# A change to a kernel

A Trainium2 kernel in raw Bass for eight cores. Each change is traced through the code before it is run; then its result is given, and at the end why.

## The inputs

The reference program's inputs, by name, type and shape, before any split over the cores:

~~~text
L0_attn_x: float32 [16, 2048, 1024]
L0_attn_W_r: float32 [1024, 1024]
L0_attn_W_k: float32 [1024, 1024]
L0_attn_W_v: float32 [1024, 1024]
L0_attn_W_w: float32 [1024, 1024]
L0_attn_W_o: float32 [1024, 1024]
L0_attn_u: float32 [16, 64]
L0_attn_tm_r: float32 [1024]
L0_attn_tm_k: float32 [1024]
L0_attn_tm_v: float32 [1024]
L0_attn_tm_w: float32 [1024]
L0_attn_ln_w: float32 [64]
L0_attn_ln_b: float32 [64]
L0_ffn_w_gate: float32 [4096, 1024]
L0_ffn_w_up: float32 [4096, 1024]
L0_ffn_w_down: float32 [1024, 4096]
~~~

## The kernel

This version passes the check below. Parts that the changes do not touch are left out, as marked.

~~~python
import contextlib
import numpy as np
import ml_dtypes
import concourse.bass as bass
import concourse.mybir as mybir
from concourse.bass_utils import run_bass_kernel_spmd
F32 = mybir.dt.float32
F16 = mybir.dt.float16
BF16 = mybir.dt.bfloat16
F8 = mybir.dt.float8e4
AF = mybir.ActivationFunctionType
ALU = mybir.AluOpType
AX = mybir.AxisListType
BQ, T, D, H, DH = 2, 2048, 1024, 16, 64
FF = 4096
NT = 16
SEQ = 8
NG = 32
EPS = 1e-5
RND = 1536.0
C4 = float(np.exp(1e-4))
MIXI = {"w": 0, "r": 1, "k": 2, "v": 3}
NCHUNK = 96
NSTG = 4
NNEG = 2
SUM_TILES = [14, 14, 14, 14, 14, 14, 12]
QNT_TILES = [12, 12, 12, 12, 12, 12, 12, 12]
Q0 = len(SUM_TILES)
LAG = 2
def build():
    nc = bass.Bass("TRN2", target_bir_lowering=False, dynamic_dma_scratch_size=2048)
    ext = lambda n, s, d=F32: nc.dram_tensor(n, s, d, kind="ExternalInput").ap()
    scr = lambda n, s, d: nc.dram_tensor(n, s, d, kind="Internal").ap()
    x_h = ext("x", [BQ * T, D])
    wf_h = {k: ext("w%st" % k, [D, D]) for k in "wrkvo"}
    wg_h, wu_h, wd_h = ext("wgt", [D, FF]), ext("wut", [D, FF]), ext("wdt", [FF, D])
    cf_h = ext("cf", [128, 306])
    cb_h = ext("cb", [128, 322], BF16)
    out_h = nc.dram_tensor("out", [BQ * T, D], F32, kind="ExternalOutput").ap()
    g8_h, u8_h, d8_h = scr("g8", [D, FF], F8), scr("u8", [D, FF], F8), scr("d8", [FF, D], F8)
    x1_h = scr("x1", [BQ * T, D], F32)
    es = contextlib.ExitStack()
    with es:
        def alloc(stack, name, shape, d):
            return stack.enter_context(nc.sbuf_tensor(name, shape, d))
        S = lambda name: es.enter_context(nc.semaphore(name))
        cf = alloc(es, "cf_s", [128, 306], F32)
        cb = alloc(es, "cb_s", [128, 322], BF16)
        wsc = alloc(es, "wsc", [128, 16], F32)
        acc = alloc(es, "acc", [128, NCHUNK], F32)
        ones, cmat, tm, up = cf[:, 0:128], cf[:, 128:258], cf[:, 258:290], cf[:, 290:298]
        lnw, lnb, eps_c, c4_c = [cf[:, 298 + i:299 + i] for i in range(4)]
        one_c = cf[:, 0:1]
        ident, bones = cb[:, 0:128], cb[:, 128:256]
        mstr, hsel = cb[:, 256:320], cb[:, 320:322]
        with contextlib.ExitStack() as ea:
            A = lambda n, s, d: alloc(ea, n, s, d)
            W = {k: A("W" + k, [128, 8, 1024], BF16) for k in "wrkvo"}
            xT = A("xT", [128, 8, 272], BF16)
            dx = A("dx", [128, 8, 256], BF16)
            mixb = [A("mix%d" % i, [128, 8, 256], BF16) for i in range(3)]
            lp = A("lp", [128, 2, 1024], F32)
            e1 = [A("e1_%d" % i, [128, 512], F32) for i in range(2)]
            e2 = [A("e2_%d" % i, [128, 8, 65], F32) for i in range(2)]
            ekb = [A("ek%d" % i, [128, 512], F32) for i in range(2)]
            xin = [A("xin%d" % i, [128, 1024], F32) for i in range(2)]
            xln = [A("xln%d" % i, [128, 1024], BF16) for i in range(2)]
            stg = [A("stg%d" % i, [128, 1024], F32) for i in range(NSTG)]
            neg = [A("neg%d" % i, [128, 1024], BF16) for i in range(NNEG)]
            q8 = [A("q8_%d" % i, [128, 1024], F8) for i in range(2)]
            rr = [A("rr%d" % i, [128, 8, 256], F32) for i in range(2)]
            rt = A("rt", [128, 8, 256], BF16)
            kt = A("kt", [128, 8, 256], BF16)
            re = [A("re%d" % i, [128, 2, 256], BF16) for i in range(2)]
            vv = A("vv", [128, 2, 1024], BF16)
            vb = A("vb", [128, 2, 1024], BF16)
            ktT = A("ktT", [128, 8, 2, 128], BF16)
            sf = [A("sf%d" % i, [128, 1024], BF16) for i in range(2)]
            st = [A("st%d" % i, [128, 512], BF16) for i in range(2)]
            st32 = A("st32", [128, 512], F32)
            osq = [A("osq%d" % i, [128, 512], BF16) for i in range(2)]
            rstd = A("rstd", [128, 512], F32)
            tt = A("tt", [128, 512], F32)
            on = A("on", [128, 8, 256], BF16)
            xr = [A("xres%d" % i, [128, 1024], F32) for i in range(2)]
            bS = A("bS", [128, 32], F32)
            hinv = A("hinv", [128, 32], F32)
            ftr = A("ftr", [128, 8, 4], F32)
            bst = A("bst", [128, 2, 12], F32)
            mv = A("mv", [128, 2, 2], F32)
            rsd = A("rsd", [128, 2], F32)
            nb = A("nb", [128, 2], F32)
            vsum = A("vsum", [128, 2, 16], F32)
        with contextlib.ExitStack() as eb:
            B = lambda n, s, d: alloc(eb, n, s, d)
            wg = B("wg_s", [128, 8, FF], F8)
            wu = B("wu_s", [128, 8, FF], F8)
            wd = B("wd_s", [128, 32, D], F8)
            x1 = [B("x1_%d" % i, [128, 1024], F32) for i in range(4)]
            hh = B("hh", [128, 1024], F32)
            hq = B("hq", [128, 1024], F16)
            hqb = B("hqb", [128, 1024], BF16)
            hqT = [B("hqT%d" % i, [128, 8, 128], BF16) for i in range(2)]
# ... lines 104 to 113 left out
            gu = [B("gu%d" % i, [128, FF], F32) for i in range(2)]
            gq = B("gq", [128, FF], F16)
            gqb = B("gqb", [128, FF], BF16)
            gqT = B("gqT", [128, 32, 128], BF16)
            sil = [B("sil%d" % i, [128, 512], F32) for i in range(2)]
        ps = es.enter_context(nc.psum_tensor("ps", [128, 4096], F32))
        def bank(b, k=1):
            return ps[:, b * 512:(b + k) * 512]
        q_c = [S("q_const%d" % i) for i in range(2)]
        q_W = {k: S("q_W" + k) for k in "wrko"}
        q_stg = [S("q_stg%d" % i) for i in range(NSTG)]
        q_xin = [S("q_xin%d" % i) for i in range(2)]
        q_T = [S("q_T%d" % i) for i in range(2)]
# ... lines 127 to 131 left out
        q_x1 = [S("q_x1_%d" % i) for i in range(4)]
        q_out = [S("q_out%d" % i) for i in range(4)]
        s_lnr, s_xln, s_w, s_l, s_re, s_rr, s_E, s_ek, s_v, s_sq, s_rstd, s_abs = [
            S("s_" + k) for k in ("lnr", "xln", "w", "l", "re", "rr", "E", "ek", "v", "sq",
                                  "rstd", "abs")]
        v_lnst, v_nb, v_col, v_mix, v_kt, v_ak, v_b, v_st, v_mask, v_t1, v_on, v_x1 = [
            S("v_" + k) for k in ("lnst", "nb", "col", "mix", "kt", "ak", "b", "st", "mask",
                                  "t1", "on", "x1")]
        v_wv, v_abs, v_acc, v_thr, v_q8 = [S("v_" + k) for k in ("wv", "abs", "acc", "thr", "q8")]
        v_vb, g_neg = S("v_vb"), S("g_neg")
        p_w, p_r, p_args, p_k, p_b, p_v, p_o, p_sc, p_kv, p_far, p_av, p_var, p_wsum = [
            S("p_" + k) for k in ("w", "r", "args", "k", "b", "v", "o", "sc", "kv", "far",
                                  "av", "var", "wsum")]
        p_of = {"w": p_w, "r": p_r, "k": p_k, "v": p_v}
        (s_ln2, s_h, s_sil) = [S("s_" + k) for k in ("ln2", "h", "sil")]
        v_st2, v_nb2, v_gu, v_out = [S("v_" + k) for k in ("st2", "nb2", "gu", "out")]
        p_gate, p_up, p_dn = [S("p_" + k) for k in ("gate", "up", "dn")]
        v_gqb, v_hqb = S("v_gqb"), S("v_hqb")
        q_gT, q_hT = S("q_gT"), S("q_hT")
        def block(h, i):
            return h[(i // 4) * 128:(i // 4 + 1) * 128, (i % 4) * 1024:(i % 4 + 1) * 1024]
        def chunk_src(i):
            j, r = i // 32, i % 32
            return rows(wd_h, r) if j == 2 else block((wg_h, wu_h)[j], r)
        def chunk_dst(i):
            j, r = i // 32, i % 32
            return rows(d8_h, r) if j == 2 else block((g8_h, u8_h)[j], r)
        def rows(h, g):
            return h[g * 128:(g + 1) * 128, :]
        def mixbuf(kind, m):
            return mixb[(4 * m + MIXI[kind]) % 3]
        def wide(w):
            return w.rearrange("(k p) o -> p k o", p=128)
        def sum_range(n):
            a = sum(SUM_TILES[:max(n, 0)])
            return range(a, a + (SUM_TILES[n] if 0 <= n < Q0 else 0))
        def qnt_count(n):
            return QNT_TILES[n - Q0] if Q0 <= n < Q0 + len(QNT_TILES) else 0
        blk = es.enter_context(nc.Block())
        @blk.sync
        def _(sy):
            for i, (dst, src) in enumerate(((cf, cf_h), (cb, cb_h))):
                sy.dma_start(out=dst[:], in_=src).then_inc(q_c[i], 16)
            def load_x(m):
                for g in range(2):
                    if m >= 1:
                        sy.wait_ge(s_xln, 2 * (m - 1) + g + 1)
                    sy.dma_start(out=xin[g][:], in_=rows(x_h, 2 * m + g)).then_inc(q_xin[g], 16)
            def turn_x(m):
                sy.wait_ge(v_col, m + 1)
                for g in range(2):
                    sy.wait_ge(s_xln, 2 * m + g + 1)
                    sy.dma_start_transpose(out=xT[:, :, 16 + 128 * g:144 + 128 * g],
                                           in_=xln[g][:]).then_inc(q_T[g], 16)
            def turn_kt(m):
                for h in range(2):
                    sy.wait_ge(v_kt, 4 * m + 2 * h + 2)
                    if m >= 1:
                        sy.wait_ge(p_kv, 4 * m)
                    sy.dma_start_transpose(
                        out=ktT[:, 4 * h:4 * h + 4, :, :].rearrange("p a b c -> p (a b) c"),
                        in_=kt[:, 4 * h:4 * h + 4, :].rearrange("p a b -> p (a b)")
                        ).then_inc(q_ktT[h], 16)
            def load_xres(n):
                for g in range(2):
                    if n >= 1:
                        sy.wait_ge(q_x1st[g], 16 * n)
                    sy.dma_start(out=xr[g][:], in_=rows(x_h, 2 * n + g)).then_inc(q_xres[g], 16)
            def store_x1(n):
                for g in range(2):
                    sy.wait_ge(v_x1, 4 * n + 2 * g + 2)
                    sy.dma_start(out=rows(x1_h, 2 * n + g), in_=xr[g][:]).then_inc(q_x1st[g], 16)
# ... lines 204 to 218 left out
            for i in range(2):
                sy.wait_ge(q_x1st[i], 16 * NT)
                sy.wait_ge(q_q8[i], 16 * (NCHUNK // 2))
            sy.wait_ge(v_on, 4 * NT)
            sy.wait_ge(p_o, 4 * NT)
# ... lines 224 to 227 left out
            def tr_h(g):
                sy.wait_ge(v_hqb, g + 1)
                if g >= 2:
                    sy.wait_ge(p_up, 8 * (g - 1))
                sy.dma_start_transpose(out=hqT[g % 2][:], in_=hqb[:]).then_inc(q_hT, 16)
            def tr_g(g):
                sy.wait_ge(v_gqb, g + 1)
                if g >= 1:
                    sy.wait_ge(p_dn, g)
                sy.dma_start_transpose(out=gqT[:], in_=gqb[:]).then_inc(q_gT, 16)
# ... lines 238 to 254 left out
            sy.wait_ge(v_out, NG)
            sy.dma_start(out=rows(out_h, NG - 1), in_=x1[(NG - 1) % 4][:]
                         ).then_inc(q_out[(NG - 1) % 4], 16)
            for i in range(4):
                sy.wait_ge(q_out[i], 16 * (NG // 4))
        @blk.gpsimd
        def _(gp):
            def stage(j, src):
                gp.dma_start(out=stg[j % NSTG][:], in_=src).then_inc(q_stg[j % NSTG], 16)
            def staged(j):
                gp.wait_ge(q_stg[j % NSTG], 16 * (j // NSTG + 1))
            def sum_free(i):
                if i < 0:
                    gp.wait_ge(v_wv, 8 + i + 1)
                elif i % 2:
                    gp.wait_ge(v_abs, i // 2 + 1)
                else:
                    gp.wait_ge(s_abs, i // 2 + 1)
            def cut(i):
                staged(8 + NCHUNK + i)
                if i >= NNEG:
                    gp.wait_ge(v_q8, i - NNEG + 1)
                gp.tensor_scalar(neg[i % NNEG][:], stg[i % NSTG][:],
                                 wsc[:, 3 + i // 32:4 + i // 32], None, ALU.is_lt
                                 ).then_inc(g_neg, 1)
            def put(i):
                gp.wait_ge(v_q8, i + 1)
                gp.dma_start(out=chunk_dst(i), in_=q8[i % 2][:]).then_inc(q_q8[i % 2], 16)
                if i + NSTG < NCHUNK:
                    stage(8 + NCHUNK + i + NSTG, chunk_src(i + NSTG))
            gp.dma_start(out=W["w"][:], in_=wide(wf_h["w"])).then_inc(q_W["w"], 16)
            gp.dma_start(out=W["r"][:], in_=wide(wf_h["r"])).then_inc(q_W["r"], 16)
            for c in range(NSTG):
                stage(c, rows(wf_h["v"], c))
            gp.dma_start(out=W["k"][:], in_=wide(wf_h["k"])).then_inc(q_W["k"], 16)
            for c in range(NSTG, 8):
                gp.wait_ge(v_wv, c - NSTG + 1)
                stage(c, rows(wf_h["v"], c))
            gp.dma_start(out=W["o"][:], in_=wide(wf_h["o"])).then_inc(q_W["o"], 16)
            for n in range(NT):
                for i in sum_range(n):
                    sum_free(i - NSTG)
                    stage(8 + i, chunk_src(i))
                if n == Q0:
                    for i in range(NSTG):
                        sum_free(NCHUNK - NSTG + i)
                        stage(8 + NCHUNK + i, chunk_src(i))
                    gp.wait_ge(v_thr, 1)
                a = sum(QNT_TILES[:max(n - Q0, 0)])
                for i in range(a, a + qnt_count(n)):
                    cut(i)
                    if i >= LAG:
                        put(i - LAG)
                if n + 1 == Q0 + len(QNT_TILES):
                    for i in range(NCHUNK - LAG, NCHUNK):
                        put(i)
        @blk.scalar
        def _(sc):
            sums = [0]
            def sum_chunk(n):
                i = sums[0]
                if i in sum_range(n):
                    sc.wait_ge(q_stg[i % NSTG], 16 * ((8 + i) // NSTG + 1))
                    sc.activation(stg[i % NSTG][:], stg[i % NSTG][:], AF.Abs,
                                  accum_out=acc[:, i:i + 1]).then_inc(s_abs, 1)
                    sums[0] += 2
            def ln_rstd(m):
                sc.wait_ge(v_lnst, m + 1)
                sc.activation(rsd[:], mv[:, :, 1], AF.Ln, bias=eps_c)
                sc.drain()
                sc.activation(rsd[:], rsd[:], AF.Exp, scale=-0.5).then_inc(s_lnr, 1)
            def ln_apply(m):
                sc.wait_ge(v_nb, m + 1)
                for g in range(2):
                    if m >= 1:
                        sc.wait_ge(q_T[g], 16 * m)
                    sc.activation(xln[g][:], xin[g][:], AF.Identity, bias=nb[:, g:g + 1],
                                  scale=rsd[:, g:g + 1]).then_inc(s_xln, 1)
            def w_evac(m, u):
                g, hf = u // 2, u % 2
                sc.wait_ge(p_w, 4 * m + u + 1)
                if u == 0 and m >= 1:
                    sc.wait_ge(p_args, 8 * m)
                sc.activation(lp[:, g, hf * 512:(hf + 1) * 512], bank(u % 2), AF.Exp, scale=-1.0
                              ).then_inc(s_w, 1)
                if hf:
                    sc.drain()
                    sc.activation(lp[:, g, :], lp[:, g, :], AF.Ln, bias=c4_c, scale=C4
                                  ).then_inc(s_l, 1)
            def r_evac(m, u):
                sc.wait_ge(p_r, 4 * m + u + 1)
                if u == 0 and m >= 2:
                    sc.wait_ge(v_on, 4 * (m - 1))
                sc.activation(rr[m % 2][:, 2 * u:2 * u + 2, :].rearrange("p a b -> p (a b)"),
                              bank(u % 2), AF.Exp, scale=-1.0).then_inc(s_re, 1)
            def r_fin(m, h):
                r = rr[m % 2][:, 4 * h:4 * h + 4, :].rearrange("p a b -> p (a b)")
                sc.drain()
                sc.activation(r, r, AF.Ln, bias=one_c)
                sc.drain()
                sc.activation(r, r, AF.Exp, scale=-1.0).then_inc(s_rr, 1)
            def decay(m, rc):
                p = rc // 2
                sc.wait_ge(p_args, 8 * m + rc + 1)
                if rc % 2 == 0 and 4 * m + p >= 2:
                    sc.wait_ge(v_ak, 4 * m + p - 1)
                a = bank(2 + rc % 2)[:, 0:260].rearrange("p (c t) -> p c t", t=65)
                h = rc % 2
                sc.activation(e1[p % 2][:, h * 256:(h + 1) * 256].rearrange("p (c t) -> p c t", t=64),
                              a[:, :, 0:64], AF.Exp)
                sc.activation(e2[p % 2][:, 4 * h:4 * h + 4, :], a, AF.Exp, scale=-1.0
                              ).then_inc(s_E, 1)
            def ek(m, p):
                sc.wait_ge(p_k, 4 * m + p + 1)
                for h in range(2):
                    sc.activation(ekb[p % 2][:, h * 256:(h + 1) * 256],
                                  bank(4 + p % 2)[:, h * 256:(h + 1) * 256], AF.Exp,
                                  bias=up[:, 2 * p + h:2 * p + h + 1]).then_inc(s_ek, 1)
            def v_evac(m, u):
                g, hf = u // 2, u % 2
                sc.wait_ge(p_v, 4 * m + u + 1)
                if u == 0 and m >= 1:
                    sc.wait_ge(p_av, 4 * m)
                    sc.wait_ge(v_vb, 2 * m)
                sc.activation(vv[:, g, hf * 512:(hf + 1) * 512], bank(u % 2), AF.Copy
                              ).then_inc(s_v, 1)
            def square(n, c):
                sc.wait_ge(p_av, 4 * n + c + 1)
                if 4 * n + c >= 2:
                    sc.wait_ge(p_var, 4 * n + c - 1)
                sc.activation(osq[c % 2][:], bank(6 + c % 2), AF.Square).then_inc(s_sq, 1)
            def rs(n, c):
                k = 4 * n + c
                sc.wait_ge(p_var, k + 1)
                if k >= 1:
                    sc.wait_ge(v_t1, k)
                sc.activation(rstd[:], bank(5), AF.Ln, bias=eps_c, scale=1.0 / DH)
                sc.drain()
                sc.activation(rstd[:], rstd[:], AF.Exp, scale=-0.5).then_inc(s_rstd, 1)
            def unit(m, i):
                if m < NT:
                    if i < 4:
                        w_evac(m, i)
                    else:
                        r_evac(m, i - 4)
                    if i == 5:
                        r_fin(m, 0)
            def part_a(n):
                for c in range(4):
                    unit(n + 1, 2 * c)
                    if c >= 1:
                        rs(n, c - 1)
                    square(n, c)
                    unit(n + 1, 2 * c + 1)
                    if c < 3:
                        sum_chunk(n)
                rs(n, 3)
            def part_b(n):
                m = n + 1
                if m < NT:
                    for p in range(4):
                        decay(m, 2 * p)
                        decay(m, 2 * p + 1)
                        if p == 0:
                            r_fin(m, 1)
                        ek(m, p)
                        sum_chunk(n)
                    for u in range(4):
                        v_evac(m, u)
                    if m + 2 < NT:
                        ln_rstd(m + 2)
                        ln_apply(m + 2)
            for i in range(2):
                sc.wait_ge(q_c[i], 16)
            ln_rstd(0)
            ln_apply(0)
            for i in range(8):
                unit(0, i)
            ln_rstd(1)
            ln_apply(1)
            part_b(-1)
            for n in range(NT):
                part_a(n)
                part_b(n)
            def ln2(g):
                sc.wait_ge(v_st2, g + 1)
                sc.activation(rs2[:, 0:1], mv2[:, 1:2], AF.Ln, bias=eps_c)
                sc.drain()
                sc.activation(rs2[:, 1:2], rs2[:, 0:1], AF.Exp, scale=-0.5).then_inc(s_ln2, 1)
            def h_apply(g):
                sc.wait_ge(v_nb2, g + 1)
                sc.activation(hh[:], x1[g % 4][:], AF.Identity, bias=nb2[:, 0:1],
                              scale=rs2[:, 1:2]).then_inc(s_h, 1)
            def silu(g, fc):
                k = 8 * g + fc
                sc.wait_ge(p_gate, k + 1)
                if k >= 2:
                    sc.wait_ge(v_gu, k - 1)
                sc.activation(sil[fc % 2][:], bank(fc % 2), AF.Silu,
                              scale=dqg[:, g % 2:g % 2 + 1]).then_inc(s_sil, 1)
            for g in range(2):
                ln2(g)
# ... lines 457 to 459 left out
            for g in range(NG):
                for fc in range(8):
                    if g + 1 < NG:
                        silu(g + 1, fc)
                    if fc == 2 and g + 2 < NG:
                        ln2(g + 2)
                    if fc == 4 and g + 2 < NG:
                        h_apply(g + 2)
        @blk.vector
        def _(v):
            qn = [0, 0]
            sums = [1]
            def sum_chunk(n):
                i = sums[0]
                if i in sum_range(n):
                    v.wait_ge(q_stg[i % NSTG], 16 * ((8 + i) // NSTG + 1))
                    v.tensor_reduce(acc[:, i:i + 1], stg[i % NSTG][:], axis=AX.X, op=ALU.add,
                                    apply_absolute_value=True).then_inc(v_abs, 1)
                    sums[0] += 2
            def q_chunk(n, last=False):
                if not last:
                    sum_chunk(n)
                    if qn[1] >= qnt_count(n):
                        return
                    qn[1] += 1
                    if n == Q0 and qn[1] <= LAG:
                        return
                i = qn[0]
                v.wait_ge(g_neg, i + 1)
                if i >= 2:
                    v.wait_ge(q_q8[i % 2], 16 * (i // 2))
                v.scalar_tensor_tensor(q8[i % 2][:], stg[i % NSTG][:], wsc[:, i // 32:i // 32 + 1],
                                       neg[i % NNEG][:], ALU.is_gt, ALU.subtract, saturate=False
                                       ).then_inc(v_q8, 1)
                qn[0] += 1
            def center_v():
                for c in range(8):
                    v.wait_ge(q_stg[c % NSTG], 16 * (c // NSTG + 1))
                    w3 = stg[c % NSTG][:].rearrange("p (h j) -> p h j", j=64)
                    v.reduce_sum(vsum[:, c % 2, :], w3, axis=AX.X)
                    v.drain()
                    v.scalar_tensor_tensor(W["v"][:, c, :].rearrange("p (h j) -> p h j", j=64),
                                           vsum[:, c % 2, :].unsqueeze(2).broadcast_to((128, 16, 64)),
                                           -1.0 / 64, w3, ALU.mult, ALU.add).then_inc(v_wv, 1)
            def w_total():
                v.wait_ge(s_abs, NCHUNK // 2)
                v.drain()
                v.reduce_sum(wsc[:, 12:15], acc[:].rearrange("p (j c) -> p j c", j=3), axis=AX.X
                             ).then_inc(v_acc, 1)
            def w_scales():
                v.wait_ge(p_wsum, 1)
                v.tensor_scalar(wsc[:, 9:12], ps[:, 7 * 512:7 * 512 + 3], 1.0 / (FF * D), 1e-5,
                                ALU.mult, ALU.max)
                v.drain()
                v.tensor_scalar(wsc[:, 0:3], wsc[:, 9:12], 0.5, None, ALU.mult)
                v.tensor_scalar(wsc[:, 3:6], wsc[:, 9:12], -0.5, None, ALU.mult)
                v.tensor_scalar(wsc[:, 6:9], wsc[:, 9:12], 1.0 / 127.0, None, ALU.mult)
                v.drain()
                v.engine_nop().then_inc(v_thr, 1)
            def ln_stats(m):
                for g in range(2):
                    v.wait_ge(q_xin[g], 16 * (m + 1))
                    for hf in range(2):
                        v.bn_stats(bst[:, g, 6 * hf:6 * hf + 6], xin[g][:, 512 * hf:512 * (hf + 1)])
                v.drain()
                v.bn_aggr(mv[:, 0, :], bst[:, 0, :])
                v.bn_aggr(mv[:, 1, :], bst[:, 1, :])
                v.drain()
                v.engine_nop().then_inc(v_lnst, 1)
            def ln_nb(m):
                v.wait_ge(s_lnr, m + 1)
                if m >= 1:
                    v.wait_ge(s_xln, 2 * m)
                v.scalar_tensor_tensor(nb[:], mv[:, :, 0], -1.0, rsd[:], ALU.mult, ALU.mult
                                       ).then_inc(v_nb, 1)
            def column(m):
                if m % SEQ == 0:
                    v.memset(xT[:, :, 15:16], 0.0).then_inc(v_col, 1)
                else:
                    v.tensor_copy(xT[:, :, 15:16], xT[:, :, 271:272]).then_inc(v_col, 1)
            def delta(m):
                for g in range(2):
                    v.wait_ge(q_T[g], 16 * (m + 1))
                v.tensor_sub(dx[:], xT[:, :, 16:272], xT[:, :, 15:271])
                v.drain()
            def mix(kind, m, a, b):
                i = MIXI[kind]
                if 4 * m + i >= 3 and a == 0:
                    pk, pn = "wrkv"[(4 * m + i - 3) % 4], (4 * m + i - 3) // 4
                    v.wait_ge(p_of[pk], 4 * (pn + 1))
                dst = mixbuf(kind, m)
                for dc in range(a, b):
                    v.scalar_tensor_tensor(dst[:, dc, :], dx[:, dc, :],
                                           tm[:, i * 8 + dc:i * 8 + dc + 1],
                                           xT[:, dc, 15:271], ALU.mult, ALU.add
                                           ).then_inc(v_mix, 1)
# ... lines 556 to 576 left out
            def factors():
                h3 = hinv[:].rearrange("p (a b) -> p a b", b=4)
                v.drain()
                v.tensor_mul(ftr[:, :, 1:4], h3[:, :, 0:3], h3[:, :, 1:4])
                v.tensor_copy(ftr[:, :, 0:1], h3[:, :, 0:1])
                v.drain()
            def b_copy(m):
                v.wait_ge(p_b, 4 * m + 4)
                if m >= 1:
                    v.wait_ge(v_vb, 2 * m)
                v.tensor_copy(bS[:], bank(6)[:, 0:32]).then_inc(v_b, 1)
            def times_b(m):
                v.wait_ge(v_b, m + 1)
                if m >= 1:
                    v.wait_ge(p_av, 4 * m)
                for g in range(2):
                    v.wait_ge(s_v, 4 * m + 2 * g + 2)
                    v.tensor_tensor(
                        vb[:, g, :].rearrange("p (h j) -> p h j", j=64),
                        vv[:, g, :].rearrange("p (h j) -> p h j", j=64),
                        bS[:, 16 * g:16 * g + 16].unsqueeze(2).broadcast_to((128, 16, 64)),
                        ALU.mult).then_inc(v_vb, 1)
            def by_head(t):
                return t.rearrange("p (a b) -> p a b", a=8)
# ... lines 601 to 619 left out
            def mask(n, g):
                v.wait_ge(p_sc, 2 * n + g + 1)
                if n >= 1:
                    v.wait_ge(p_av, 4 * (n - 1) + 2 * g + 2)
                v.tensor_mul(sf[g][:].rearrange("p (h t) -> p h t", t=64),
                             bank(2, 2).rearrange("p (h t) -> p h t", t=64),
                             mstr.unsqueeze(1).broadcast_to((128, 16, 64))).then_inc(v_mask, 1)
            def norm1(n, c):
                v.wait_ge(s_rstd, 4 * n + c + 1)
                if 4 * n + c >= 1:
                    v.wait_ge(v_on, 4 * n + c)
                v.scalar_tensor_tensor(tt[:], bank(6 + c % 2), lnw, rstd[:], ALU.mult, ALU.mult
                                       ).then_inc(v_t1, 1)
            def norm2(n, c):
                if c == 0 and n >= 1:
                    v.wait_ge(p_o, 4 * n)
                v.wait_ge(v_t1, 4 * n + c + 1)
                v.scalar_tensor_tensor(on[:, :, c * 64:(c + 1) * 64], by_head(tt[:]), lnb,
                                       rr[n % 2][:, :, c * 64:(c + 1) * 64], ALU.add, ALU.mult
                                       ).then_inc(v_on, 1)
            def o_add(n, u):
                g, hf = u // 2, u % 2
                v.wait_ge(p_o, 4 * n + u + 1)
                if hf == 0:
                    v.wait_ge(q_xres[g], 16 * (n + 1))
                cols = slice(hf * 512, (hf + 1) * 512)
                v.tensor_add(xr[g][:, cols], xr[g][:, cols], bank(u % 2)).then_inc(v_x1, 1)
            def part_a(n):
                m = n + 1
                if n == Q0:
                    w_total()
                state(n, 0)
                mask(n, 0)
                for c in range(4):
# ... lines 654 to 658 left out
                    kind, a = "kkvv"[c], 4 * (c % 2)
                    if m < NT:
                        mix(kind, m, a, a + 2)
                    if c >= 1:
                        norm2(n, c - 1)
                    if m < NT:
                        mix(kind, m, a + 2, a + 4)
                    if n == Q0 and c == 0:
                        w_scales()
                    q_chunk(n)
                if m + 1 < NT:
                    v.drain()
                    column(m + 1)
            def part_b(n):
                m = n + 1
                if m < NT:
                    ak_pair(m, 0)
                if n >= 0:
                    norm1(n, 3)
                    norm2(n, 3)
                if m < NT:
                    q_chunk(n)
                    for p in range(1, 4):
                        ak_pair(m, p)
                        q_chunk(n)
                    factors()
                    b_copy(m)
                    if m + 2 < NT:
                        ln_stats(m + 2)
                    q_chunk(n)
                    if m + 1 < NT:
                        delta(m + 1)
                        mix("w", m + 1, 0, 8)
                    if m + 2 < NT:
                        ln_nb(m + 2)
                if n >= 0:
                    for u in range(4):
                        o_add(n, u)
                        if m + 1 < NT:
                            mix("r", m + 1, 2 * u, 2 * u + 2)
                        if u < 3:
                            q_chunk(n)
                elif m + 1 < NT:
                    mix("r", m + 1, 0, 8)
                if m < NT:
                    times_b(m)
                if n + 1 == Q0 + len(QNT_TILES):
                    for i in range(LAG):
                        q_chunk(n, True)
                qn[1] = 0
            for i in range(2):
                v.wait_ge(q_c[i], 16)
            ln_stats(0)
            ln_nb(0)
            column(0)
            delta(0)
            mix("w", 0, 0, 8)
            mix("r", 0, 0, 8)
            ln_stats(1)
# ... lines 718 to 727 left out
            def stats2(g):
                v.wait_ge(q_x1[g % 4], 16 * (g // 4 + 1))
                v.bn_stats(bst2[:, 0:6], x1[g % 4][:, 0:512])
                v.bn_stats(bst2[:, 6:12], x1[g % 4][:, 512:1024])
                v.drain()
                v.bn_aggr(mv2[:], bst2[:]).then_inc(v_st2, 1)
            def nbias2(g):
                v.wait_ge(s_ln2, g + 1)
                v.scalar_tensor_tensor(nb2[:, 0:1], mv2[:, 0:1], -1.0, rs2[:, 1:2], ALU.mult,
                                       ALU.mult).then_inc(v_nb2, 1)
            def h_quant(g):
                i = g % 2
# ... lines 740 to 753 left out
                v.drain()
                v.tensor_scalar(hqb[:], hq[:], -RND, None, ALU.add).then_inc(v_hqb, 1)
            def prod(g, fc):
                k = 8 * g + fc
                v.wait_ge(p_up, k + 1)
                v.wait_ge(s_sil, k + 1)
                dst = gu[g % 2][:, fc * 512:(fc + 1) * 512]
                v.scalar_tensor_tensor(dst, bank(2 + fc % 2), dqu[:, g % 2:g % 2 + 1],
                                       sil[fc % 2][:], ALU.mult, ALU.mult).then_inc(v_gu, 1)
                v.drain()
                v.reduce_max(gmx[:, fc:fc + 1], dst, axis=AX.X, apply_absolute_value=True)
            def g_quant(g):
# ... lines 766 to 781 left out
                v.drain()
                v.tensor_scalar(gqb[:], gq[:], -RND, None, ALU.add).then_inc(v_gqb, 1)
            def final(g):
                v.wait_ge(p_dn, g + 1)
                v.scalar_tensor_tensor(x1[g % 4][:], bank(4, 2), dqd[:, g % 2:g % 2 + 1],
                                       x1[g % 4][:], ALU.mult, ALU.add).then_inc(v_out, 1)
            for g in range(2):
                stats2(g)
# ... lines 790 to 808 left out
        def _(t):
# ... lines 810 to 846 left out
            def unit(m, i):
                if m < NT:
                    if i < 4:
                        w_unit(m, i)
                    else:
                        r_unit(m, i - 4)
            def args(m, rc):
                if rc == 0:
                    t.wait_ge(s_l, 2 * (m + 1))
                if rc >= 2:
                    t.wait_ge(s_E, 8 * m + rc - 1)
                elif m >= 1:
                    t.wait_ge(v_mask, 2 * m)
                for g in range(2):
                    i = t.matmul(bank(2 + rc % 2)[:, g * 130:(g + 1) * 130],
                                 lp[:, g, rc * 128:(rc + 1) * 128], cmat, start=True, stop=True)
                i.then_inc(p_args, 1)
# ... lines 864 to 884 left out
            def b_pair(m, p):
                t.wait_ge(v_ak, 4 * m + p + 1)
                if p == 0 and m >= 1:
                    t.wait_ge(v_t1, 4 * (m - 1) + 3)
                for h in range(2):
                    for g in range(2):
                        c = 16 * g + 2 * (2 * p + h)
                        i = t.matmul(bank(6)[:, c:c + 2], re[p % 2][:, h, g * 128:(g + 1) * 128],
                                     hsel, start=True, stop=True)
                i.then_inc(p_b, 1)
# ... lines 895 to 927 left out
            def part(b, rb, h):
                return ps[rb:rb + 64, b * 512 + h * 64:b * 512 + (h + 1) * 64]
# ... lines 930 to 958 left out
            def av(n, c):
                g, rb = c // 2, 64 * (c % 2)
                tok = slice(c * 64, (c + 1) * 64)
                t.wait_ge(v_mask, 2 * n + g + 1)
                t.wait_ge(v_vb, 2 * n + g + 1)
                if c == 0:
                    t.wait_ge(v_b, n + 1)
                elif c >= 2:
                    t.wait_ge(v_t1, 4 * n + c - 1)
                elif n >= 1:
                    t.wait_ge(v_t1, 4 * n)
                if n == Q0 and c == 1:
                    t.wait_ge(v_thr, 1)
                far = 64 - rb
                def carried(hp, rc):
                    return t.matmul(part(6 + c % 2, hp, rc),
                                    st[c % 2][hp:hp + 64, rc * 64:rc * 64 + 64],
                                    rt[hp:hp + 64, rc, tok], start=(rc == 0), stop=False,
                                    tile_position=(hp, hp))
                def within(hp, rc):
                    h = slice((2 * rc + hp // 64) * 64, (2 * rc + hp // 64 + 1) * 64)
                    t.matmul(part(6 + c % 2, hp, rc), vv[rb:rb + 64, g, h],
                             sf[g][rb:rb + 64, hp * 8 + rc * 64:hp * 8 + rc * 64 + 64],
                             start=False, stop=False, tile_position=(rb, hp))
                    return t.matmul(part(6 + c % 2, hp, rc), vb[rb:rb + 64, g, h],
                                    ident[rb:rb + 64, rb:rb + 64], start=False, stop=(rc == 7),
                                    tile_position=(rb, hp))
                for rc in range(8):
# ... lines 987 to 990 left out
                    within(rb, rc)
                t.wait_ge(p_far, 4 * n + c + 1)
                for rc in range(8):
                    i = within(far, rc)
                i.then_inc(p_av, 1)
            def var(n, c):
                t.wait_ge(s_sq, 4 * n + c + 1)
                if c >= 1:
                    t.wait_ge(s_rstd, 4 * n + c)
                t.matmul(bank(5), bones, osq[c % 2][:], start=True, stop=True).then_inc(p_var, 1)
            def w_sums():
                t.wait_ge(v_acc, 1)
                t.wait_ge(v_t1, 4 * Q0)
                t.matmul(ps[:, 7 * 512:7 * 512 + 3], ones, wsc[:, 12:15], start=True, stop=True
                         ).then_inc(p_wsum, 1)
            def part_a(n):
                front(n, 0)
                for c in range(4):
                    kv(n, c)
                    if n == Q0 and c == 0:
                        w_sums()
                    unit(n + 1, 2 * c)
# ... lines 1013 to 1019 left out
            def part_b(n):
                m = n + 1
                if m < NT:
                    args(m, 0)
                    args(m, 1)
                    for p in range(4):
                        k_pair(m, p)
                        if p < 3:
                            args(m, 2 * p + 2)
                            args(m, 2 * p + 3)
                        if p >= 1:
                            b_pair(m, p - 1)
                    v_unit(m, 0)
                    b_pair(m, 3)
                    for u in range(1, 4):
                        v_unit(m, u)
                if n >= 0:
                    for u in range(4):
                        o_unit(n, u)
# ... lines 1039 to 1044 left out
            def gate_up(g, fc):
                k = 8 * g + fc
                if fc == 0:
                    t.wait_ge(q_hT, 16 * (g + 1))
                if k >= 2:
                    t.wait_ge(v_gu, k - 1)
                for b, w, done in ((fc % 2, wg, p_gate), (2 + fc % 2, wu, p_up)):
                    for kc in range(8):
                        i = t.matmul(bank(b), hqT[g % 2][:, kc, :],
                                     w[:, kc, fc * 512:(fc + 1) * 512],
                                     start=(kc == 0), stop=(kc == 7))
                    i.then_inc(done, 1)
            def down(g):
                t.wait_ge(q_gT, 16 * (g + 1))
                if g >= 1:
                    t.wait_ge(v_out, g)
                for hf in range(2):
                    for kc in range(32):
                        i = t.matmul(bank(4 + hf), gqT[:, kc, :],
                                     wd[:, kc, hf * 512:(hf + 1) * 512],
                                     start=(kc == 0), stop=(kc == 31))
                i.then_inc(p_dn, 1)
# ... lines 1067 to 1072 left out
            for g in range(NG):
# ... lines 1074 to 1076 left out
                down(g)
    return nc
def _prep_inputs(ip):
    f = lambda k: np.asarray(ip[k], np.float32)
    x = f("L0_attn_x")
    cf = np.zeros((128, 306), np.float32)
    cf[:, 0:128] = 1.0
    s = np.arange(128)[:, None]
    for j in range(2):
        t = np.arange(65)[None, :]
        cf[:, 128 + 65 * j:193 + 65 * j] = (s // 64 == j) * np.where(s % 64 >= t, 0.5, -0.5)
    for m, k in enumerate(["tm_w", "tm_r", "tm_k", "tm_v"]):
        cf[:, 258 + 8 * m:266 + 8 * m] = f("L0_attn_" + k).reshape(8, 128).T
    cf[:, 290:298] = f("L0_attn_u").reshape(8, 128).T
    cf[:, 298] = np.tile(f("L0_attn_ln_w"), 2)
    cf[:, 299] = np.tile(f("L0_attn_ln_b"), 2)
    cf[:, 300], cf[:, 301] = EPS, C4
    cb = np.zeros((128, 322), np.float32)
    cb[:, 0:128] = np.eye(128)
    cb[:, 128:256] = s // 64 == np.arange(128)[None, :] // 64
    cb[:, 256:320] = np.arange(64)[None, :] > s % 64
    cb[:, 320:322] = s // 64 == np.arange(2)[None, :]
    tr = lambda k: np.ascontiguousarray(f(k).T)
    base = {
        "wwt": tr("L0_attn_W_w"), "wrt": tr("L0_attn_W_r"), "wkt": tr("L0_attn_W_k"),
        "wvt": tr("L0_attn_W_v"), "wot": tr("L0_attn_W_o"),
        "wgt": tr("L0_ffn_w_gate"), "wut": tr("L0_ffn_w_up"), "wdt": tr("L0_ffn_w_down"),
        "cf": cf, "cb": cb.astype(ml_dtypes.bfloat16),
    }
    return [dict(base, x=np.ascontiguousarray(x[2 * c:2 * c + 2]).reshape(BQ * T, D))
            for c in range(8)]
def kernel(**inputs):
    in_maps = _prep_inputs(inputs)
    nc = build()
    res = run_bass_kernel_spmd(nc, in_maps, core_ids=list(range(8)))
    return np.concatenate([r["out"].reshape(BQ, T, D) for r in res.results], axis=0
                          ).astype(np.float32)
~~~

## The check

Each version is built for the chip and then run in the instruction-level simulator with its race detector on. The run must end, and the outputs must be finite and agree with the reference within bounds. A version can fail by a data race, a semaphore race, a deadlock, NaN or inf, wrong values, a read of memory that it has not written, or a refusal by the build. The simulator fills memory that was never written with NaN and refuses most reads of bytes that still belong to an earlier tile. The race detector takes semaphore waits and drains, with what follows from them, as order. Queue order serves between TensorE's matmuls and transposes, except in the row-tile case below; on another engine it does not order a compute instruction's write after an earlier compute instruction's read, whatever the distance. It also counts as data races, when nothing orders them, two engines on one PSUM bank and 32-partition quadrant, reads included; two matmuls from different row tiles of one tiling mode into one bank and quadrant; and two Pool instructions in which different Q7 cores both read or both write the same 16 partitions, the cores being counted from each operand's start partition. A wait on an engine's compute instruction covers its earlier compute instructions. Most reads of SBUF or PSUM bytes last written under another tensor's name are refused, padding included.

## Change 1, to the kernel above

~~~diff
--- before.py
+++ after.py
@@ -22,11 +22,12 @@
 MIXI = {"w": 0, "r": 1, "k": 2, "v": 3}
 NCHUNK = 96
 NSTG = 4
-NNEG = 2
+NRND = 3
 SUM_TILES = [14, 14, 14, 14, 14, 14, 12]
 QNT_TILES = [12, 12, 12, 12, 12, 12, 12, 12]
 Q0 = len(SUM_TILES)
 LAG = 2
+DLAG = 1
 def build():
     nc = bass.Bass("TRN2", target_bir_lowering=False, dynamic_dma_scratch_size=2048)
     ext = lambda n, s, d=F32: nc.dram_tensor(n, s, d, kind="ExternalInput").ap()
@@ -47,10 +48,9 @@
         cf = alloc(es, "cf_s", [128, 306], F32)
         cb = alloc(es, "cb_s", [128, 322], BF16)
         wsc = alloc(es, "wsc", [128, 16], F32)
-        acc = alloc(es, "acc", [128, NCHUNK], F32)
         ones, cmat, tm, up = cf[:, 0:128], cf[:, 128:258], cf[:, 258:290], cf[:, 290:298]
         lnw, lnb, eps_c, c4_c = [cf[:, 298 + i:299 + i] for i in range(4)]
-        one_c = cf[:, 0:1]
+        one_c, rnd_c = cf[:, 0:1], cf[:, 302:303]
         ident, bones = cb[:, 0:128], cb[:, 128:256]
         mstr, hsel = cb[:, 256:320], cb[:, 320:322]
         with contextlib.ExitStack() as ea:
@@ -66,7 +66,7 @@
             xin = [A("xin%d" % i, [128, 1024], F32) for i in range(2)]
             xln = [A("xln%d" % i, [128, 1024], BF16) for i in range(2)]
             stg = [A("stg%d" % i, [128, 1024], F32) for i in range(NSTG)]
-            neg = [A("neg%d" % i, [128, 1024], BF16) for i in range(NNEG)]
+            rw = [A("rw%d" % i, [128, 1024], F16) for i in range(NRND)]
             q8 = [A("q8_%d" % i, [128, 1024], F8) for i in range(2)]
             rr = [A("rr%d" % i, [128, 8, 256], F32) for i in range(2)]
             rt = A("rt", [128, 8, 256], BF16)
@@ -78,7 +78,7 @@
             sf = [A("sf%d" % i, [128, 1024], BF16) for i in range(2)]
             st = [A("st%d" % i, [128, 512], BF16) for i in range(2)]
             st32 = A("st32", [128, 512], F32)
-            osq = [A("osq%d" % i, [128, 512], BF16) for i in range(2)]
+            osq = A("osq", [128, 512], BF16)
             rstd = A("rstd", [128, 512], F32)
             tt = A("tt", [128, 512], F32)
             on = A("on", [128, 8, 256], BF16)
@@ -90,7 +90,8 @@
             mv = A("mv", [128, 2, 2], F32)
             rsd = A("rsd", [128, 2], F32)
             nb = A("nb", [128, 2], F32)
-            vsum = A("vsum", [128, 2, 16], F32)
+            acc = q8[0][:].bitcast(F32)
+            vsum = q8[1][:].bitcast(F32)[:, 0:32].rearrange("p (a h) -> p a h", a=2)
         with contextlib.ExitStack() as eb:
             B = lambda n, s, d: alloc(eb, n, s, d)
             wg = B("wg_s", [128, 8, FF], F8)
@@ -138,7 +139,7 @@
             S("v_" + k) for k in ("lnst", "nb", "col", "mix", "kt", "ak", "b", "st", "mask",
                                   "t1", "on", "x1")]
         v_wv, v_abs, v_acc, v_thr, v_q8 = [S("v_" + k) for k in ("wv", "abs", "acc", "thr", "q8")]
-        v_vb, g_neg = S("v_vb"), S("g_neg")
+        v_vb, v_rw, s_rw = [S(k) for k in ("v_vb", "v_rw", "s_rw")]
         p_w, p_r, p_args, p_k, p_b, p_v, p_o, p_sc, p_kv, p_far, p_av, p_var, p_wsum = [
             S("p_" + k) for k in ("w", "r", "args", "k", "b", "v", "o", "sc", "kv", "far",
                                   "av", "var", "wsum")]
@@ -261,8 +262,6 @@
         def _(gp):
             def stage(j, src):
                 gp.dma_start(out=stg[j % NSTG][:], in_=src).then_inc(q_stg[j % NSTG], 16)
-            def staged(j):
-                gp.wait_ge(q_stg[j % NSTG], 16 * (j // NSTG + 1))
             def sum_free(i):
                 if i < 0:
                     gp.wait_ge(v_wv, 8 + i + 1)
@@ -270,18 +269,13 @@
                     gp.wait_ge(v_abs, i // 2 + 1)
                 else:
                     gp.wait_ge(s_abs, i // 2 + 1)
-            def cut(i):
-                staged(8 + NCHUNK + i)
-                if i >= NNEG:
-                    gp.wait_ge(v_q8, i - NNEG + 1)
-                gp.tensor_scalar(neg[i % NNEG][:], stg[i % NSTG][:],
-                                 wsc[:, 3 + i // 32:4 + i // 32], None, ALU.is_lt
-                                 ).then_inc(g_neg, 1)
+            def refill(i):
+                if i + NSTG < NCHUNK:
+                    gp.wait_ge(s_rw, i + 1)
+                    stage(8 + NCHUNK + i + NSTG, chunk_src(i + NSTG))
             def put(i):
                 gp.wait_ge(v_q8, i + 1)
                 gp.dma_start(out=chunk_dst(i), in_=q8[i % 2][:]).then_inc(q_q8[i % 2], 16)
-                if i + NSTG < NCHUNK:
-                    stage(8 + NCHUNK + i + NSTG, chunk_src(i + NSTG))
             gp.dma_start(out=W["w"][:], in_=wide(wf_h["w"])).then_inc(q_W["w"], 16)
             gp.dma_start(out=W["r"][:], in_=wide(wf_h["r"])).then_inc(q_W["r"], 16)
             for c in range(NSTG):
@@ -299,10 +293,9 @@
                     for i in range(NSTG):
                         sum_free(NCHUNK - NSTG + i)
                         stage(8 + NCHUNK + i, chunk_src(i))
-                    gp.wait_ge(v_thr, 1)
                 a = sum(QNT_TILES[:max(n - Q0, 0)])
                 for i in range(a, a + qnt_count(n)):
-                    cut(i)
+                    refill(i)
                     if i >= LAG:
                         put(i - LAG)
                 if n + 1 == Q0 + len(QNT_TILES):
@@ -310,7 +303,7 @@
                         put(i)
         @blk.scalar
         def _(sc):
-            sums = [0]
+            sums, qn = [0], [0, 0]
             def sum_chunk(n):
                 i = sums[0]
                 if i in sum_range(n):
@@ -318,6 +311,19 @@
                     sc.activation(stg[i % NSTG][:], stg[i % NSTG][:], AF.Abs,
                                   accum_out=acc[:, i:i + 1]).then_inc(s_abs, 1)
                     sums[0] += 2
+            def q_chunk(n):
+                if qn[1] >= qnt_count(n):
+                    return
+                i = qn[0]
+                if i == 0:
+                    sc.wait_ge(v_thr, 1)
+                sc.wait_ge(q_stg[i % NSTG], 16 * ((8 + NCHUNK + i) // NSTG + 1))
+                if i >= NRND:
+                    sc.wait_ge(v_q8, i - NRND + 1)
+                sc.activation(rw[i % NRND][:], stg[i % NSTG][:], AF.Identity, bias=rnd_c,
+                              scale=wsc[:, i // 32:i // 32 + 1]).then_inc(s_rw, 1)
+                qn[0] += 1
+                qn[1] += 1
             def ln_rstd(m):
                 sc.wait_ge(v_lnst, m + 1)
                 sc.activation(rsd[:], mv[:, :, 1], AF.Ln, bias=eps_c)
@@ -380,9 +386,9 @@
                               ).then_inc(s_v, 1)
             def square(n, c):
                 sc.wait_ge(p_av, 4 * n + c + 1)
-                if 4 * n + c >= 2:
-                    sc.wait_ge(p_var, 4 * n + c - 1)
-                sc.activation(osq[c % 2][:], bank(6 + c % 2), AF.Square).then_inc(s_sq, 1)
+                if 4 * n + c >= 1:
+                    sc.wait_ge(p_var, 4 * n + c)
+                sc.activation(osq[:], bank(6 + c % 2), AF.Square).then_inc(s_sq, 1)
             def rs(n, c):
                 k = 4 * n + c
                 sc.wait_ge(p_var, k + 1)
@@ -408,6 +414,8 @@
                     unit(n + 1, 2 * c + 1)
                     if c < 3:
                         sum_chunk(n)
+                    if c >= 1:
+                        q_chunk(n)
                 rs(n, 3)
             def part_b(n):
                 m = n + 1
@@ -419,11 +427,17 @@
                             r_fin(m, 1)
                         ek(m, p)
                         sum_chunk(n)
+                        q_chunk(n)
                     for u in range(4):
                         v_evac(m, u)
+                        if u == 1:
+                            q_chunk(n)
                     if m + 2 < NT:
                         ln_rstd(m + 2)
                         ln_apply(m + 2)
+                    for i in range(4):
+                        q_chunk(n)
+                qn[1] = 0
             for i in range(2):
                 sc.wait_ge(q_c[i], 16)
             ln_rstd(0)
@@ -482,16 +496,22 @@
                     if qn[1] >= qnt_count(n):
                         return
                     qn[1] += 1
-                    if n == Q0 and qn[1] <= LAG:
+                    if n == Q0 and qn[1] <= DLAG:
                         return
                 i = qn[0]
-                v.wait_ge(g_neg, i + 1)
+                v.wait_ge(s_rw, i + 1)
+                v.tensor_scalar(rw[i % NRND][:], rw[i % NRND][:], -RND, 1.0, ALU.add, ALU.min
+                                ).then_inc(v_rw, 1)
+                if i >= 1:
+                    q_end(i - 1)
+                qn[0] += 1
+            def q_end(i):
+                v.wait_ge(v_rw, i + 1)
                 if i >= 2:
                     v.wait_ge(q_q8[i % 2], 16 * (i // 2))
-                v.scalar_tensor_tensor(q8[i % 2][:], stg[i % NSTG][:], wsc[:, i // 32:i // 32 + 1],
-                                       neg[i % NNEG][:], ALU.is_gt, ALU.subtract, saturate=False
-                                       ).then_inc(v_q8, 1)
-                qn[0] += 1
+                v.tensor_scalar(q8[i % 2][:], rw[i % NRND][:], -1.0, None, ALU.max,
+                                saturate=False
+                                ).then_inc(v_q8, 1)
             def center_v():
                 for c in range(8):
                     v.wait_ge(q_stg[c % NSTG], 16 * (c // NSTG + 1))
@@ -504,15 +524,14 @@
             def w_total():
                 v.wait_ge(s_abs, NCHUNK // 2)
                 v.drain()
-                v.reduce_sum(wsc[:, 12:15], acc[:].rearrange("p (j c) -> p j c", j=3), axis=AX.X
+                v.reduce_sum(wsc[:, 12:15], acc[:, 0:NCHUNK].rearrange("p (j c) -> p j c", j=3), axis=AX.X
                              ).then_inc(v_acc, 1)
             def w_scales():
                 v.wait_ge(p_wsum, 1)
                 v.tensor_scalar(wsc[:, 9:12], ps[:, 7 * 512:7 * 512 + 3], 1.0 / (FF * D), 1e-5,
                                 ALU.mult, ALU.max)
                 v.drain()
-                v.tensor_scalar(wsc[:, 0:3], wsc[:, 9:12], 0.5, None, ALU.mult)
-                v.tensor_scalar(wsc[:, 3:6], wsc[:, 9:12], -0.5, None, ALU.mult)
+                v.reciprocal(wsc[:, 0:3], wsc[:, 9:12])
                 v.tensor_scalar(wsc[:, 6:9], wsc[:, 9:12], 1.0 / 127.0, None, ALU.mult)
                 v.drain()
                 v.engine_nop().then_inc(v_thr, 1)
@@ -665,7 +684,8 @@
                         mix(kind, m, a + 2, a + 4)
                     if n == Q0 and c == 0:
                         w_scales()
-                    q_chunk(n)
+                    if c >= 1:
+                        q_chunk(n)
                 if m + 1 < NT:
                     v.drain()
                     column(m + 1)
@@ -689,6 +709,7 @@
                     if m + 1 < NT:
                         delta(m + 1)
                         mix("w", m + 1, 0, 8)
+                    q_chunk(n)
                     if m + 2 < NT:
                         ln_nb(m + 2)
                 if n >= 0:
@@ -703,8 +724,9 @@
                 if m < NT:
                     times_b(m)
                 if n + 1 == Q0 + len(QNT_TILES):
-                    for i in range(LAG):
+                    for i in range(DLAG):
                         q_chunk(n, True)
+                    q_end(NCHUNK - 1)
                 qn[1] = 0
             for i in range(2):
                 v.wait_ge(q_c[i], 16)
@@ -997,7 +1019,7 @@
                 t.wait_ge(s_sq, 4 * n + c + 1)
                 if c >= 1:
                     t.wait_ge(s_rstd, 4 * n + c)
-                t.matmul(bank(5), bones, osq[c % 2][:], start=True, stop=True).then_inc(p_var, 1)
+                t.matmul(bank(5), bones, osq[:], start=True, stop=True).then_inc(p_var, 1)
             def w_sums():
                 t.wait_ge(v_acc, 1)
                 t.wait_ge(v_t1, 4 * Q0)
@@ -1090,7 +1112,7 @@
     cf[:, 290:298] = f("L0_attn_u").reshape(8, 128).T
     cf[:, 298] = np.tile(f("L0_attn_ln_w"), 2)
     cf[:, 299] = np.tile(f("L0_attn_ln_b"), 2)
-    cf[:, 300], cf[:, 301] = EPS, C4
+    cf[:, 300], cf[:, 301], cf[:, 302], cf[:, 303] = EPS, C4, RND, -RND
     cb = np.zeros((128, 322), np.float32)
     cb[:, 0:128] = np.eye(128)
     cb[:, 128:256] = s // 64 == np.arange(128)[None, :] // 64
~~~

### Trace

1. Hunks, in order.
- Constants: `NNEG` goes; `NRND = 3` and `DLAG = 1` come.
- `acc` leaves the outer stack and `rnd_c = cf[:, 302:303]` is named.
- `neg` (2 × 2048 B) becomes `rw` (3 × 2048 B, F16); `osq` goes from two buffers to one.
- `acc` becomes a bitcast of `q8[0]`, `vsum` of `q8[1]`.
- Semaphore `g_neg` is replaced by `v_rw` and `s_rw`.
- Pool: `staged`, `cut` and the wait on `v_thr` go; `refill` waits `s_rw`; `put` no longer stages.
- Scalar: new `q_chunk` (Identity from `stg` into `rw`), called in `part_a` and `part_b`; `square` waits one `p_var` more.
- Vector: `q_chunk` subtracts RND and takes min 1; `q_end` takes max -1 into `q8`; `w_total` slices `acc`; `w_scales` takes a reciprocal; slots move; the tail changes.
- Tensor: `var` reads the single `osq`. Host: columns 302 and 303 of `cf`.

2. Space. Per partition, W is 81920 B. Adding xT 4352, dx 4096, mixb 12288, lp 8192, e1 4096, e2 4160, ekb 4096, xin 8192, xln 4096, stg 16384 gives 151872. rw 6144, q8 2048, rr 16384, rt and kt 8192, re 2048, vv and vb 8192, ktT 4096, sf 4096 bring 203072. st 2048, st32 2048, osq 1024, rstd 2048, tt 2048, on 4096, xr 8192 bring 224576. The small tiles add 512 and cf, cb, wsc 1932: 227020. The limit is about 229376 − 2048 of DMA scratch, or about 227,200. Rounding to 32 B adds 116, so 227136, which fits. Rounding to 64 B would exceed it; the Trainium skill states no such rounding. The old total was 512 B lower. The fit is narrow but holds on the raw sum.

3. Are the aliases safe? The views carry the names `q8_0` and `q8_1`, so no foreign name is read. `acc` needs 96 of 256 floats. Every column is written by a Scalar (even) or Vector (odd) sum before `w_total`, which waits `s_abs` 48 and drains. The first `q8[0]` write is `q_end(0)`: it follows `v_acc` → `w_sums` → `p_wsum` → `w_scales`, so the read is complete. `vsum` is read only in `center_v`; the drains in `w_scales` come between it and `q_end(1)`. Inside `center_v` the drain at c+1 separates the read at c from the rewrite at c+2. Closed.

4. The `rw` ring. Scalar chunk i writes `rw[i % 3]` after `v_q8 >= i-2`, that is after `q_end(i-3)` read the same buffer. Chunk 3 waits `v_q8` 1; chunk 95 waits 93. Vector waits `s_rw >= i+1`, rewrites in place, and `q_end(i)` waits `v_rw >= i+1`, which orders that read although both are on Vector. `q8[i % 2]` is rewritten after `q_q8[i % 2] >= 16*(i//2)`: chunk 2 waits 16, chunk 95 waits 752, all earlier puts of that parity. No pair is left unordered.

5. Staging. `refill(i)` stages j = 108+i into slot i % 4 after `s_rw >= i+1`; Scalar is now the only reader of `stg` in this phase. Scalar waits 16*((104+i)//4+1): chunk 0 432, chunk 95 800. Each next load of a slot follows the wait for the previous one, so each threshold has one set of increments. Refills end at i = 91, loading chunk 95.

6. Do slot counts agree? Scalar per n: three in `part_a`, four after `ek`, one after `v_evac` 1, four at the end: 12. Vector: three in `part_a`, four with the `ak_pair`s, two around `mix("w")`, three with `o_add`: 12. Both run n = 7 to 14, where m ≤ 15 < NT. Vector's first slot returns, so slot s handles chunk s−1 and `q_end(s-2)`; the tail handles 95, `q_end(94)`, `q_end(95)`. Totals are 96 each.

7. Can the two engines deadlock? Scalar slot s needs Vector slot s−1; Vector slot s needs Scalar slot s−1. By place within n:
- Scalar slots 1, 2, 3 need Vector slots 0, 1, 2, whose `norm2(n, c-1)` needs `rs(n,0)`, `rs(n,1)`, `rs(n,2)`, each before the respective Scalar slot.
- Scalar slot 4 needs Vector slot 3, behind `ak_pair(m,0)` and `norm1(n,3)`; decay 0 and 1, `ek(m,0)` and `rs(n,3)` precede it. Slots 5 to 7 follow the same pattern for pairs 1 to 3.
- Scalar slot 8 needs Vector 7, behind `b_copy` and `ln_stats`. `b_pair(m,3)` needs only `v_unit(m,0)` before it.
- `ln_apply(m+2)` needs `ln_nb`, which follows Vector slot 8, which needs only Scalar slot 7, and that precedes `ln_apply`.
- Scalar 10 and 11 need Vector 9 and 10, behind `o_add(n,0)` and `o_add(n,1)`; the `v_evac`s they may rest on are earlier.
- Scalar slot 0 of n+1 needs Vector slot 11, before `times_b`, behind `o_add(n,2)`.

The reverse direction: Vector slot 1 needs Scalar slot 0, behind `square(n,1)`, whose `av(n,1)` needs earlier masks and `norm1`s. Vector slot 9 needs Scalar slot 8, behind `ln_apply(m+2)`, whose `q_T` wait equals the one `delta(m+1)` already passed. The left-out lines of Vector's and Tensor's `part_a`, and of sync, are not judged.

8. Pool within the loop: iteration i waits `s_rw` i+1, then `put(i-2)` waits `v_q8` i−1, which needs `s_rw` i. `q_end(i)` needs `put(i-2)`, which needs `s_rw` i+1, earlier than the `s_rw` i+2 its slot already took. No cycle. At n = 7 Scalar waits `v_thr` in c = 1; Vector posts it at c = 0 from `w_sums`, which follows `kv(n,0)`. Its `s_abs` 48 was met in n = 6.

9. Sums after the slot move: Vector still has 12 calls for 7 odd chunks. Scalar sum k needs Vector sum k−3 freed; Vector's places lag Scalar's by one quarter at most. Closed.

10. Single `osq`: `square(n,c)` waits `p_var >= 4n+c`. For c ≥ 1 the preceding `rs(n,c-1)` waits the same value, and for c = 0 `rs(n-1,3)` did. The wait adds no edge that could close a cycle, and it orders the overwrite after the matmul's read.

11. Values. `wsc[:, 0:3]` is now 1/scale. fp32 gives w/scale + 1536, and F16 spacing there is 1, so the store rounds to an integer, ties to even. Subtracting 1536 is exact; min 1 and max −1 give −1, 0, 1, exact in F8. fp32 spacing at 1536 is 2^-13, so only weights within about 6e-5 of a half can flip. Column 302 is filled with RND; column 303 is unused. `wsc[:, 3:6]` has no remaining printed reader.

12. Operands: Identity with [P,1] fp32 bias and scale is the form of `ln_apply`; `tensor_scalar` and `reciprocal` on SBUF are Vector work. Whether `tensor_scalar` takes `saturate=False` is for the builder; the printed code uses it on `scalar_tensor_tensor` only.

13. Phase change: sync waits all `q_q8`, which implies every `v_q8`, `v_rw` and `s_rw`, so `rw`, `stg` and `q8` are quiet before reuse. Some of the lines there are left out.

14. Forecast: no fault follows from the printed lines. The riskiest new access is Scalar's write of `rw[i % NRND]`, closed by `sc.wait_ge(v_q8, i - NRND + 1)`. Residual risk lies in the narrow space, the keyword and unseen lines. A pass is expected.

Verdict before the run: it passes the check (chance of passing: 77 in 100).

### Result

The version passed the check.

## Why change 1 passed

A near version deadlocked:

~~~text
DeadlockException: Deadlock detected!
simulate(): machine quiescent with 5 timeline(s) still parked — deadlock:
  Core 0: DVE waits for ACT, ACT waits for DVE.
  Core 0: DVE is stuck at I-6114 (EventSemaphore, just before kernel.py:547): s_lnr (Sem133) is 10 and must be >= 11. ACT I-2522 (Activation, kernel.py:330) would add 1, but comes 15 instructions after I-2507, where ACT is stuck; 5 more instructions would add to it.
  Core 0: ACT is stuck at I-2507 (EventSemaphore, just before kernel.py:322): v_q8 (Sem161) is 6 and must be >= 7. DVE I-6127 (TensorScalarPtr, kernel.py:507) would add 1, but comes 13 instructions after I-6114, where DVE is stuck; 89 more instructions would add to it.
[cut]
~~~

From that version to this one:

~~~diff
--- before.py
+++ after.py
@@ -28,4 +28,5 @@
 Q0 = len(SUM_TILES)
 LAG = 2
+DLAG = 1
 def build():
     nc = bass.Bass("TRN2", target_bir_lowering=False, dynamic_dma_scratch_size=2048)
@@ -414,5 +415,6 @@
                     if c < 3:
                         sum_chunk(n)
-                    q_chunk(n)
+                    if c >= 1:
+                        q_chunk(n)
                 rs(n, 3)
             def part_b(n):
@@ -429,8 +431,11 @@
                     for u in range(4):
                         v_evac(m, u)
-                        q_chunk(n)
+                        if u == 1:
+                            q_chunk(n)
                     if m + 2 < NT:
                         ln_rstd(m + 2)
                         ln_apply(m + 2)
+                    for i in range(4):
+                        q_chunk(n)
                 qn[1] = 0
             for i in range(2):
@@ -492,5 +497,5 @@
                         return
                     qn[1] += 1
-                    if n == Q0 and qn[1] <= LAG:
+                    if n == Q0 and qn[1] <= DLAG:
                         return
                 i = qn[0]
@@ -680,5 +685,6 @@
                     if n == Q0 and c == 0:
                         w_scales()
-                    q_chunk(n)
+                    if c >= 1:
+                        q_chunk(n)
                 if m + 1 < NT:
                     v.drain()
@@ -704,4 +710,5 @@
                         delta(m + 1)
                         mix("w", m + 1, 0, 8)
+                    q_chunk(n)
                     if m + 2 < NT:
                         ln_nb(m + 2)
@@ -718,5 +725,5 @@
                     times_b(m)
                 if n + 1 == Q0 + len(QNT_TILES):
-                    for i in range(LAG):
+                    for i in range(DLAG):
                         q_chunk(n, True)
                     q_end(NCHUNK - 1)
~~~

The riskiest place is the two-way wait between Scalar and Vector around `ln_rstd(m + 2)` and `ln_nb(m + 2)`. Scalar chunk i waits for `v_q8` to reach i-2, which `q_end(i - 3)` posts in the Vector call handling chunk i-2.

In the near version, with LAG 2, that is Vector call i of the tile, so Scalar call s needs Vector call s. Scalar made all twelve calls (4 + 4 + 4) before `ln_rstd`. Vector made nine (4 + 4 + 1) before `ln_nb` and three after.

The message fits tile 7: Scalar waits for `v_q8` 7, so it is at chunk 9. `v_q8` is 6, so Vector has finished its call 8 and is parked in `ln_nb(10)` on `s_lnr` 11. The `ln_rstd(10)` that would post it lies behind Scalar's chunk 9.

In the passing version DLAG is 1, so Scalar call s needs Vector call s-1. Scalar makes eight calls (3 + 4 + 1) before `ln_rstd`, the last needing Vector call 6. The other four follow `ln_apply`. The added Vector `q_chunk(n)` before `ln_nb` is call 8 and, of Scalar's posts, waits only for the `s_rw` of call 7, also before `ln_rstd`; its `q_end` waits besides for `v_rw` and for an earlier put. The rule comes from the code's in-order queues and waits; the message names the pair.

On a chip. No chip run of this version is shown, and a pass in the simulator leaves that open.

The trace in hindsight. The forecast was right. Step 7 decided it: it paired the calls of both engines and set `ln_nb` against `ln_apply`. Two of its words are too strong. "needs only Scalar slot 7" is false: in tile 7 that slot's `q_end(6)` also waits for `q_q8[0]` 48, the put of chunk 4. "needs only v_unit(m,0) before it" is false: `b_pair(m, 3)` also waits for `v_ak` 4m+4. Neither wait leads back to `ln_rstd`. Step 9's "one quarter at most" was a guess, and step 7 leaned on left-out lines. The result settles the narrow space of step 2 and the `saturate=False` keyword of step 12 for this build.

To carry over. When a ring between two in-order engines is spread over slots of other work, number the slots on both engines with the lag, and check that no slot before one engine's post needs a slot behind the other engine's wait for that post.
